# A change to a kernel

A Trainium2 kernel in raw Bass. Each change is traced through the code before it is run; then its result is given, and at the end why.

## The inputs

From the reference program:

~~~python
kernel_name = 'mk_seq_preln_d1_jaxref_r4_17151c'
_drawn_inputs = setup_inputs
def setup_inputs(seed: int=0):
    np.random.seed(seed)
    _w = jnp.asarray
    def _L0_attn_setup():
        import jax, jax.numpy as jnp
        import numpy as np
        DIM_MODEL = 512
        DQK = 64
        DV = 64
        NUM_HEADS = 32
        NUM_GROUPS = 8
        H_PER_G = NUM_HEADS // NUM_GROUPS
        ROPE_THETA = 10000.0
        RMS_EPS = 1e-06
        def _rope(x):
            d = x.shape[-1]
            s = x.shape[-2]
            inv_freq = 1.0 / ROPE_THETA ** (jnp.arange(0, d, 2, dtype=jnp.float32) / d)
            ang = jnp.arange(s, dtype=jnp.float32)[:, None] * inv_freq[None, :]
            cos, sin = (jnp.cos(ang), jnp.sin(ang))
            x1, x2 = (x[..., :d // 2], x[..., d // 2:])
            return jnp.concatenate([x1 * cos - x2 * sin, x2 * cos + x1 * sin], axis=-1)
        key = jax.random.key(seed)
        k1, k2, k3 = jax.random.split(key, 3)
        b, s = (2, 512)
        concat = NUM_HEADS * DQK + NUM_GROUPS * (DQK + DV)
        x = jax.random.normal(k1, (b, s, DIM_MODEL), dtype=jnp.float32)
        w_in = jax.random.normal(k2, (concat, DIM_MODEL), dtype=jnp.float32) * DIM_MODEL ** (-0.5)
        w_out = jax.random.normal(k3, (DIM_MODEL, NUM_HEADS * DV), dtype=jnp.float32) * (NUM_HEADS * DV) ** (-0.5)
        rms_w = jnp.ones((DIM_MODEL,), dtype=jnp.float32)
        return {'x': x, 'w_in': w_in, 'w_out': w_out, 'rms_w': rms_w}
    _L0_attn_in = _L0_attn_setup()
    def _L0_ffn_setup():
        import jax, jax.numpy as jnp
        import numpy as np
        D_MODEL = 512
        D_EXPERT = 2048
        EPS = 1e-08
        def ternary_quant(w):
            scale = jnp.mean(jnp.abs(w)) + EPS
            q = jnp.clip(jnp.round(w / scale), -1.0, 1.0) * scale
            return w + jax.lax.stop_gradient(q - w)
        key = jax.random.key(seed)
        k_x, k_up, k_gate, k_down = jax.random.split(key, 4)
        std_in = 1.0 / np.sqrt(D_MODEL)
        std_exp = 1.0 / np.sqrt(D_EXPERT)
        return {'x': jax.random.normal(k_x, (4, 512, D_MODEL), dtype=jnp.float32), 'W_up': jax.random.normal(k_up, (D_EXPERT, D_MODEL), dtype=jnp.float32) * std_in, 'W_gate': jax.random.normal(k_gate, (D_EXPERT, D_MODEL), dtype=jnp.float32) * std_in, 'W_down': jax.random.normal(k_down, (D_MODEL, D_EXPERT), dtype=jnp.float32) * std_exp}
    _L0_ffn_in = _L0_ffn_setup()
    _d = {'L0_attn_x': _L0_attn_in['x'], 'L0_attn_w_in': _L0_attn_in['w_in'], 'L0_attn_w_out': _L0_attn_in['w_out'], 'L0_attn_rms_w': _L0_attn_in['rms_w'], 'L0_ffn_W_up': _L0_ffn_in['W_up'], 'L0_ffn_W_gate': _L0_ffn_in['W_gate'], 'L0_ffn_W_down': _L0_ffn_in['W_down']}
    _x0 = _d['L0_attn_x']
    _d['L0_attn_x'] = jax.random.normal(jax.random.fold_in(jax.random.key(seed), 1), (1, 2048, 512), dtype=_x0.dtype)
    del _x0
    return _d
def setup_inputs(seed=0):
    import zlib
    import numpy as np
    out = dict(_drawn_inputs(seed))
    spreads = {'L0_attn_rms_w': (1.0, 0.6)}
    factors = {}
    for name, (base, spread) in spreads.items():
        noise = np.random.default_rng([zlib.crc32(name.encode()), seed]).standard_normal(out[name].shape)
        drawn = base * np.exp(spread * noise) if base else spread * noise
        out[name] = jnp.asarray(drawn.astype(out[name].dtype))
    for name, factor in factors.items():
        out[name] = (out[name] * factor).astype(out[name].dtype)
    return out
~~~

## The kernel

This version passes the check below. Parts that the changes do not touch are left out, as marked.

~~~python
import math
from contextlib import ExitStack
import numpy as np
import concourse.bass as bass
from concourse import mybir
F32 = mybir.dt.float32
F16 = mybir.dt.float16
ALU = mybir.AluOpType
ACT = mybir.ActivationFunctionType
AX = mybir.AxisListType
P = 128
S = 2048
D = 512
KT = D // P
TT = S // P
DH = 64
GROUPS = 8
HG = 4
GC = HG * DH + 2 * DH
C = HG * GROUPS * DH
CT = C // P
CHUNK = 512
TPC = CHUNK // P
NCH = S // CHUNK
E = 2048
ET = E // P
LN_EPS = 1e-5
RMS_EPS = 1e-6
Q_EPS = 1e-8
W_SCALE = 256.0
M_SCALE = 16.0
SCALE = DH ** -0.5
VW = DH + 1 + DH + 1
VU = 2 * DH + 1
def ternary_weights(nc, mats, tern_dram, scales_dram):
    N = D * E // P
    PIECE = 2048
    NP = N // PIECE
    with ExitStack() as ctx:
        sb = lambda name, shape, dt: ctx.enter_context(nc.sbuf_tensor(name, shape, dt))
        sem = lambda name: ctx.enter_context(nc.semaphore(name))
# ... lines 42 to 50 left out
        pt = ctx.enter_context(nc.psum_tensor("abs_psum", [P, 512], F32))
# ... lines 52 to 78 left out
        def _(act):
            for m in range(3):
                act.wait_ge(loaded[m], 16 * NP)
                for i in range(NP):
                    if m or i:
                        act.wait_ge(summed, m * NP + i)
                    nc.scalar.activation(junk[:, :], raw[:, m % 2, i * PIECE:(i + 1) * PIECE], ACT.Abs,
                                         accum_out=sums[:, m, i:i + 1]).then_inc(summed, 1)
        @block.tensor
        def _(pe):
            pe.wait_ge(ones_set, 1)
            for m in range(3):
                pe.wait_ge(totalled, m + 1)
                nc.tensor.matmul(pt[:, m:m + 1], ones[:, :], total[:, m:m + 1], start=True,
                                 stop=True).then_inc(spread, 1)
        @block.vector
        def _(dve):
            nc.vector.memset(ones[:, :], 1.0).then_inc(ones_set, 1)
            for m in range(3):
# ... lines 98 to 100 left out
                nc.vector.tensor_scalar(scale[:, m:m + 1], pt[:, m:m + 1], 1.0 / (D * E), Q_EPS,
                                        ALU.mult, ALU.add).then_inc(scaled, 1)
                dve.wait_ge(scaled, 3 * m + 1)
                nc.vector.tensor_scalar(half[:, m, 0:1], scale[:, m:m + 1], 0.5, None,
# ... lines 105 to 118 left out
def normalise(nc, x, rms_w, ident_dram, resid_dram, yh, yl):
    x_v = x[0].rearrange("(n p) d -> p n d", p=P)
    r_v = resid_dram.rearrange("(n p) d -> n p d", p=P)
    with ExitStack() as ctx:
        sb = lambda name, shape, dt: ctx.enter_context(nc.sbuf_tensor(name, shape, dt))
        sem = lambda name: ctx.enter_context(nc.semaphore(name))
        ident = sb("n_ident", [P, P], F32)
        rmsw = sb("rmsw", [P, D], F32)
        xin = sb("xin", [P, TT, D], F32)
        stats = sb("n_stats", [P, 2, 6], F32)
        mv = sb("n_mv", [P, 2, 2], F32)
        veps = sb("n_veps", [P, 2], F32)
        rstd = sb("n_rstd", [P, 2], F32)
        ln = sb("n_ln", [P, 2, D], F32)
        z = sb("n_z", [P, TT, D], F32)
        sq = sb("n_sq", [P, 2, D], F32)
        ssq = sb("n_ssq", [P, 2], F32)
# ... lines 136 to 139 left out
        pt = ctx.enter_context(nc.psum_tensor("n_pt", [P, 2, KT, P], F32))
# ... lines 141 to 159 left out
        def _(sp):
            sp.dma_start(ident[:, :], ident_dram).then_inc(const_in, 16)
            sp.dma_start(rmsw[:, :], rms_w.rearrange("(a d) -> a d", a=1).to_broadcast([P, D])).then_inc(const_in, 16)
            for c in range(NCH):
                tiles = slice(c * TPC, (c + 1) * TPC)
                sp.dma_start(xin[:, tiles, :], x_v[:, tiles, :]).then_inc(x_in[c], 16)
            for n in range(TT):
                sp.wait_ge(z_ready, n + 1)
                sp.dma_start(r_v[n], z[:, n, :]).then_inc(z_out, 16)
            sp.wait_ge(z_out, 16 * TT)
        @block.vector
        def _(dve):
            nc.vector.memset(mhalf[:, :], -0.5).then_inc(half_set, 1)
            def low_part(n):
                dve.wait_ge(hi_ready, n + 1)
                nc.vector.tensor_tensor(yl[:, :, n * P:(n + 1) * P], pt[:, n % 2], yh[:, :, n * P:(n + 1) * P],
                                        ALU.subtract).then_inc(lo_ready, 1)
            dve.wait_ge(const_in, 32)
            for n in range(TT):
                b = n % 2
                dve.wait_ge(x_in[n // TPC], 16)
# ... lines 181 to 187 left out
                dve.wait_ge(aggr, n + 1)
                nc.vector.tensor_scalar(veps[:, b:b + 1], mv[:, b, 1:2], LN_EPS, None, ALU.add).then_inc(var_ready, 1)
                if n:
                    low_part(n - 1)
# ... lines 192 to 194 left out
                dve.wait_ge(ln_ready, n + 1)
                nc.vector.tensor_tensor(z[:, n, :], xin[:, n, :], ln[:, b, :], ALU.add).then_inc(z_ready, 1)
                dve.wait_ge(rrms_ready, n + 1)
                if n >= 2:
                    dve.wait_ge(yt_ready, n - 1)
                nc.vector.scalar_tensor_tensor(y[:, b, :], ln[:, b, :], rrms[:, b:b + 1], rmsw[:, :],
                                               ALU.mult, ALU.mult).then_inc(y_ready, 1)
            low_part(TT - 1)
        @block.gpsimd
        def _(pool):
            pool.wait_ge(half_set, 1)
            for n in range(TT):
                b = n % 2
                pool.wait_ge(var_ready, n + 1)
                nc.gpsimd.tensor_tensor(rstd[:, b:b + 1], veps[:, b:b + 1], mhalf[:, :], ALU.pow).then_inc(rstd_ready, 1)
                pool.wait_ge(ssq_ready, n + 1)
                nc.gpsimd.tensor_scalar(meps[:, b:b + 1], ssq[:, b:b + 1], 1.0 / D, RMS_EPS, ALU.mult,
                                        ALU.add).then_inc(ms_ready, 1)
                pool.wait_ge(ms_ready, n + 1)
                nc.gpsimd.tensor_tensor(rrms[:, b:b + 1], meps[:, b:b + 1], mhalf[:, :], ALU.pow).then_inc(rrms_ready, 1)
        @block.scalar
        def _(act):
            def high_part(n):
                act.wait_ge(yt_ready, n + 1)
                nc.scalar.activation(yh[:, :, n * P:(n + 1) * P], pt[:, n % 2], ACT.Copy).then_inc(hi_ready, 1)
            for n in range(TT):
                b = n % 2
                if n:
# ... lines 223 to 226 left out
                nc.scalar.activation(sq[:, b, :], ln[:, b, :], ACT.Square,
                                     accum_out=ssq[:, b:b + 1]).then_inc(ssq_ready, 1)
            high_part(TT - 1)
        @block.tensor
        def _(pe):
            pe.wait_ge(const_in, 32)
            for n in range(TT):
                pe.wait_ge(y_ready, n + 1)
                if n >= 2:
                    pe.wait_ge(lo_ready, n - 1)
                for k in range(KT):
                    last = nc.tensor.transpose(pt[:, n % 2, k, :], y[:, n % 2, k * P:(k + 1) * P], ident[:, :])
                last.then_inc(yt_ready, 1)
UNITS = NCH * HG
KEY_TILES = [TPC * (u // HG + 1) for u in range(UNITS)]
FIRST_STEP = [sum(KEY_TILES[:u]) for u in range(UNITS + 1)]
STEPS = FIRST_STEP[UNITS]
PIECES = STEPS
PV_LAG = 4
RING = 8
RING32 = 5
SBANKS = 3
OUT_LAG = PV_LAG - 1
POOL_STEPS = [i for i in range(STEPS) if i % 5 in (1, 3)]
DVE_STEPS = [i for i in range(STEPS) if i not in POOL_STEPS]
def step_of(i):
    u = max(w for w in range(UNITS) if FIRST_STEP[w] <= i)
    return u, i - FIRST_STEP[u]
def first_query_tile(c, j):
    return max(0, j - TPC * c)
def score_bank(i):
    return i % SBANKS if i < STEPS - 1 else 1
def bank_before(i):
    return next(p for p in range(i - 1, i - 1 - 2 * SBANKS, -1) if score_bank(p % STEPS) == score_bank(i))
EXP_AHEAD = -min(bank_before(i) for i in range(SBANKS + 1))
def opening():
    out = [(None, ("proj", 0, t), []) for t in range(TPC)]
    out += [(None, ("turn", 0, 0, part), []) for part in range(HG + 1)]
    out += [(None, ("proj", 0, TPC + i), [(0, 0, i)]) for i in range(KEY_TILES[0])]
    out += [(None, ("mrow", 0, 0) if i == 2 else None, [(0, 1, i)]) for i in range(KEY_TILES[1])]
    return out
def slots():
    out = []
    for u in range(UNITS):
        c, n = u // HG, KEY_TILES[u]
        open_slots = [j for j in range(n) if j != 1]
        spaced = lambda items: {open_slots[i * len(open_slots) // len(items)]: item for i, item in enumerate(items)}
        ahead, chunk = divmod(c + 1, NCH)
        turns = [("turn", ahead, chunk, part) for part in range(HG + 1)]
        jobs = {}
        if u % HG == 0:
            jobs = spaced(turns[:3] if c == 0 else [("proj", ahead, TPC * chunk + t) for t in range(TPC)])
        elif u % HG == 1:
            jobs = spaced(turns[3:] if c == 0 else turns)
        elif u % HG == 2 and ahead:
            jobs = spaced([("proj", ahead, TPC + t) for t in range(TPC)])
        jobs[1] = ("mrow", *divmod(u + 1, UNITS))
        nxt, w = divmod(u + 2, UNITS)
# ... lines 285 to 289 left out
OPENING = opening()
SLOTS = slots()
JOBS = [job for _, job, _ in SLOTS if job]
OPENING_JOBS = [job for _, job, _ in OPENING if job]
W_SPLIT = {FIRST_STEP[10] + 3 * kt: kt for kt in range(KT)}
TURNS = NCH * (HG + 1)
def slot(part, n):
    return part[n] if 0 <= n < len(part) else (None, None, [])
def attention(nc, w_in_t, cos_dram, sin_dram, ident_dram, half_consts, attn_dram, yh, yl):
    w_v = w_in_t.rearrange("g (k p) n -> p g k n", p=P)
# ... lines 300 to 302 left out
    with ExitStack() as ctx:
        sb = lambda name, shape, dt: ctx.enter_context(nc.sbuf_tensor(name, shape, dt))
        sem = lambda name: ctx.enter_context(nc.semaphore(name))
        ident = sb("a_ident", [P, P], F32)
        consts = sb("a_consts", [P, 4, P], F16)
        ident16, big, mask_kq, mask_qk = (consts[:, i, :] for i in range(4))
        cos = sb("a_cos", [P, TT, DH], F32)
        sin = sb("a_sin", [P, TT, DH], F32)
        wraw = sb("wraw", [P, KT, GC], F32)
        wh = sb("wh", [P, KT, GC], F16)
        wl = sb("wl", [P, KT, GC], F16)
        proj = sb("proj", [P, 2, GC], F32)
        rope_a = sb("rope_a", [P, 2, HG + 1, DH], F32)
        rope_b = sb("rope_b", [P, 2, HG + 1, DH], F32)
        roped = sb("roped", [P, TPC, HG + 1, 2, DH], F32)
        k_hl = sb("k_hl", [P, 2, S], F16)
        k_h1 = sb("k_h1", [P, 2, S], F16)
        v = sb("v", [P, 2, TT, VW], F16)
        q_hh = sb("q_hh", [P, 2, HG, CHUNK], F16)
        q_lm = sb("q_lm", [P, 2, HG, CHUNK], F16)
# ... lines 323 to 333 left out
        ps = ctx.enter_context(nc.psum_tensor("a_ps", [P, 8, 512], F32))
        sbank = lambda i: ps[:, score_bank(i), :]
        mbank = lambda i: ps[:, 3 + i % 2, :]
        obank = ps[:, 5:7, :]
        misc = ps[:, 7, :]
# ... lines 339 to 346 left out
        proj_out = sem("proj_out")
        rope_parts = sem("rope_parts")
        v_high = sem("v_high")
        roped_ready = sem("roped_ready")
        turn_high = sem("turn_high")
        turn_low = sem("turn_low")
# ... lines 353 to 369 left out
        def wait_low(eng, g, i):
            if i in POOL_STEPS:
                eng.wait_ge(low_pool, g * len(POOL_STEPS) + POOL_STEPS.index(i) + 1)
            else:
                eng.wait_ge(low_dve, g * len(DVE_STEPS) + DVE_STEPS.index(i) + 1)
        @block.sync
        def _(sp):
# ... lines 377 to 379 left out
            sp.dma_start(sin[:, :, :], sin_v).then_inc(const_in, 16)
            load_w = lambda g: sp.dma_start(wraw[:, :, :], w_v[:, bass.ds(g, 1), :, :].rearrange("p a k n -> p (a k) n"))\
                .then_inc(w_loaded, 16)
            load_w(0)
# ... lines 384 to 394 left out
        def _(pe):
            pe.wait_ge(const_in, 64)
            pe.wait_ge(ones_set, 5)
            def group(g, par, part):
                jobs_before = 0 if part is OPENING else len(OPENING_JOBS) + g * len(JOBS)
                def shared_bank_free(k):
                    if k == 0 and part is OPENING:
                        return
                    before = OPENING_JOBS if part is OPENING else JOBS
                    kind, ahead, *arg = before[k - 1] if k else OPENING_JOBS[-1]
                    if kind == "proj":
                        pe.wait_ge(proj_out, (g + ahead) * TT + arg[0] + 1)
                    elif kind == "turn":
                        pe.wait_ge(turn_low, (g + ahead) * TURNS + (HG + 1) * arg[0] + arg[1] + 1)
                    else:
                        pe.wait_ge(mrow_ready, (g + ahead) * UNITS + arg[0] + 1 + 2)
                def project(k, ahead, t):
                    if t == 0:
                        pe.wait_ge(w_low, (g + ahead + 1) * KT)
                    shared_bank_free(k)
                    tok = slice(t * P, (t + 1) * P)
                    passes = [(yh, wh), (yh, wl), (yl, wh)]
                    for kt in range(KT):
                        for n, (a, b) in enumerate(passes):
                            last = nc.tensor.matmul(misc[:, 0:GC], a[:, kt, tok], b[:, kt, :],
                                                    start=(kt == 0 and n == 0), stop=(kt == KT - 1 and n == 2))
                    last.then_inc(misc_ready, 1)
                def turn(k, ahead, c, e):
                    pe.wait_ge(roped_ready, (g + ahead) * TT + TPC * (c + 1) + 2)
                    shared_bank_free(k)
                    for t in range(TPC):
                        last = nc.tensor.transpose(misc[:, t * P:(t + 1) * P],
                                                   roped[:, t, e].rearrange("p a d -> p (a d)"), ident[:, :])
                    last.then_inc(misc_ready, 1)
                def max_rows(k, ahead, u):
                    pe.wait_ge(m_ready, (g + ahead) * UNITS + u + 1)
                    shared_bank_free(k)
                    for t in range(TPC):
                        last = nc.tensor.transpose(misc16[:, t * P:(t + 1) * P], mpre[:, u % 2, t, :], ident16)
                    last.then_inc(misc_ready, 1)
                def max_piece(ahead, u, i):
                    c, h = divmod(u, HG)
                    t, kk = divmod(i, c + 1)
                    n = FIRST_STEP[u] + i
                    if h == 0 and i == 0:
                        pe.wait_ge(turn_high, (g + ahead) * TURNS + (HG + 1) * (c + 1))
                        pe.wait_ge(turn_low, (g + ahead) * TURNS + (HG + 1) * (c + 1))
# ... lines 442 to 464 left out
                def values(i):
# ... lines 466 to 471 left out
                    for t in range(first_query_tile(c, j), TPC):
                        o = obank[:, t // 2, (t % 2) * VW:(t % 2) * VW + VU]
                        nc.tensor.matmul(o, ph[:, i % RING, t * P:(t + 1) * P], v[:, par, j, 0:VU],
                                         start=(j == 0 and t % 2 == 0), stop=False, skip_group_check=True)
                        last = nc.tensor.matmul(o[:, 0:DH + 1], pl[:, i % RING, t * P:(t + 1) * P], v[:, par, j, 0:DH + 1],
                                                start=False, stop=(j == TPC * c + t), skip_group_check=True)
                    last.then_inc(pv_done, 1)
                k = 0
                for step, job, pieces in part:
                    if step is not None:
                        scores(step)
                    if step is not None and step >= PV_LAG:
                        values(step - PV_LAG)
                    for piece in pieces:
                        max_piece(*piece)
                    if job:
                        {"proj": project, "turn": turn, "mrow": max_rows}[job[0]](k, *job[1:])
                        k += 1
                if part is SLOTS:
                    for i in range(STEPS - PV_LAG, STEPS):
                        values(i)
# ... lines 493 to 497 left out
        def _(act):
            act.wait_ge(const_in, 64)
            act.wait_ge(ones_set, 5)
            def group(g, par, part):
                jobs_before = 0 if part is OPENING else len(OPENING_JOBS) + g * len(JOBS)
                def weights_high(ahead, kt):
                    if kt == 0:
                        act.wait_ge(w_loaded, (g + ahead + 1) * 16)
                    nc.scalar.activation(wh[:, kt, :], wraw[:, kt, :], ACT.Copy, scale=W_SCALE).then_inc(w_high, 1)
                def exps(i):
                    u, j = step_of(i)
                    r = first_query_tile(u // HG, j)
                    act.wait_ge(scores_ready, g * STEPS + i + 1)
                    if i >= RING:
                        act.wait_ge(pv_done, g * STEPS + i - RING + 1)
                    if i >= RING32:
                        wait_low(act, g, i - RING32)
                    s = sbank(i)[:, r * P:CHUNK]
                    nc.scalar.activation(p32[:, i % RING32, r * P:CHUNK], s, ACT.Exp, scale=SCALE)
                    nc.scalar.activation(ph[:, i % RING, r * P:CHUNK], s, ACT.Exp, scale=SCALE).then_inc(exp_done, 1)
                def job_out(k, kind, ahead, *arg):
                    act.wait_ge(misc_ready, jobs_before + k + 1)
                    side = par ^ ahead
                    if kind == "proj":
                        t, = arg
                        act.wait_ge(roped_ready, (g + ahead) * TT + t + 1)
                        nc.scalar.activation(proj[:, t % 2, :], misc[:, 0:GC], ACT.Copy,
                                             scale=1.0 / W_SCALE).then_inc(proj_out, 1)
                    elif kind == "turn":
                        c, e = arg
                        if e < HG:
                            nc.scalar.activation(q_hh[:, c % 2, e, :], misc, ACT.Copy).then_inc(turn_high, 1)
                        else:
                            cols = slice(c * CHUNK, (c + 1) * CHUNK)
                            nc.scalar.activation(k_h1[0:DH, side, cols], misc[0:DH, :], ACT.Copy)
                            nc.scalar.activation(k_hl[:, side, cols], misc, ACT.Copy).then_inc(turn_high, 1)
                    else:
                        c, h = divmod(arg[0], HG)
                        nc.scalar.activation(q_lm[DH:P, c % 2, h, :], misc16[DH:P, 0:CHUNK], ACT.Copy)\
                            .then_inc(mrow_ready, 1)
                def unit_out(u):
                    act.wait_ge(pv_done, g * STEPS + FIRST_STEP[u + 1])
                    act.wait_ge(o_norm, g * UNITS + u + 1)
                    nc.scalar.activation(osb[:, u % 2].rearrange("p (a t) w -> p a t w", a=2), o_read,
                                         ACT.Copy).then_inc(o_out, 1)
                if part is OPENING:
                    for kt in range(KT):
                        weights_high(0, kt)
                k = 0
                for n in range(len(part) + 1):
                    step = slot(part, n)[0]
                    if step is not None:
                        exps(step)
                        if step in W_SPLIT:
                            weights_high(1, W_SPLIT[step])
                        if step - OUT_LAG in FIRST_STEP[1:]:
                            unit_out(FIRST_STEP.index(step - OUT_LAG) - 1)
                    if job := slot(part, n - 1)[1]:
                        job_out(k, *job)
                        k += 1
                if part is SLOTS:
                    unit_out(UNITS - 1)
            group(0, 0, OPENING)
            with act.Fori(0, GROUPS // 2) as pair:
                for par in range(2):
                    group(pair * 2 + par, par, SLOTS)
        @block.vector
        def _(dve):
            nc.vector.memset(k_h1[DH:P, :, :], 0.0).then_inc(ones_set, 1)
            dve.wait_ge(ones_set, 1)
            nc.vector.memset(k_h1[DH:DH + 2, :, :], M_SCALE).then_inc(ones_set, 1)
            nc.vector.memset(v[:, :, :, :], 1.0).then_inc(ones_set, 1)
            nc.vector.memset(mpre[:, :, :, :], 0.0).then_inc(ones_set, 1)
            for n, (s, ahead) in enumerate(((roped_ready, 2), (maxs_used, 2), (mrow_ready, 2), (exp_done, EXP_AHEAD),
                                             (o_out, 1), (o_norm, 2), (o_stored[0], 16), (o_stored[1], 16))):
                nc.vector.memset(credit[:, n:n + 1], 0.0).then_inc(s, ahead)
            nc.vector.memset(credit[:, 15:16], 0.0).then_inc(ones_set, 1)
            dve.wait_ge(const_in, 64)
            def group(g, par, part):
                def weights_low(ahead, kt):
                    dve.wait_ge(w_high, (g + ahead) * KT + kt + 1)
                    nc.vector.scalar_tensor_tensor(wl[:, kt, :], wraw[:, kt, :], W_SCALE, wh[:, kt, :], ALU.mult,
                                                   ALU.subtract).then_inc(w_low, 1)
                def low_part(i):
                    u, j = step_of(i)
                    r = first_query_tile(u // HG, j)
                    cols = slice(r * P, CHUNK)
                    dve.wait_ge(exp_done, g * STEPS + i + 1 + EXP_AHEAD)
                    nc.vector.tensor_tensor(pl[:, i % RING, cols], p32[:, i % RING32, cols], ph[:, i % RING, cols],
                                            ALU.subtract).then_inc(low_dve, 1)
                def reduce_piece(ahead, u, i):
                    gg, c, n = g + ahead, u // HG, FIRST_STEP[u] + i
                    t, kk = divmod(i, c + 1)
                    width = CHUNK if kk < c else (t + 1) * P
                    dve.wait_ge(maxs_ready, gg * PIECES + n + 1)
                    nc.vector.reduce_max(mpart[:, u % 2, t, kk:kk + 1], mbank(n)[:, 0:width], AX.X)\
                        .then_inc(maxs_used, 1)
                    if i < KEY_TILES[u] - 1:
                        return
                    dve.wait_ge(maxs_used, gg * PIECES + n + 1 + 2)
                    nc.vector.reduce_max(mrow[:, u % 2, :], mpart[:, u % 2, :, 0:c + 1], AX.X).then_inc(m_done, 1)
                    dve.wait_ge(m_done, gg * UNITS + u + 1)
                    dve.wait_ge(mrow_ready, gg * UNITS + u + 1)
                    high, low = mpre[:, u % 2, :, DH:DH + 1], mpre[:, u % 2, :, DH + 1:DH + 2]
                    m = mrow[:, u % 2, :].unsqueeze(2)
                    nc.vector.tensor_scalar(high, m, -1.0 / M_SCALE, None, ALU.mult).then_inc(m_high, 1)
                    dve.wait_ge(m_high, gg * UNITS + u + 1)
                    nc.vector.scalar_tensor_tensor(low, m, -1.0 / M_SCALE, high, ALU.mult,
                                                   ALU.subtract).then_inc(m_ready, 1)
                def job_low(kind, ahead, *arg):
                    gg, side = g + ahead, par ^ ahead
                    if kind == "proj":
                        t, = arg
                        vp = proj[:, t % 2, (HG + 1) * DH:GC]
                        dve.wait_ge(proj_out, gg * TT + t + 1)
                        nc.vector.tensor_copy(v[:, side, t, 0:DH], vp).then_inc(v_high, 1)
                        dve.wait_ge(v_high, gg * TT + t + 1)
                        nc.vector.tensor_tensor(v[:, side, t, DH + 1:VU], vp, v[:, side, t, 0:DH], ALU.subtract)
                        dve.wait_ge(rope_parts, gg * TT + t + 1)
                        twice = lambda a: a[:, t % 2].unsqueeze(2).broadcast_to([P, HG + 1, 2, DH])
                        nc.vector.tensor_tensor(roped[:, t % TPC], twice(rope_a), twice(rope_b), ALU.add)\
                            .then_inc(roped_ready, 1)
                    elif kind == "turn":
                        c, e = arg
                        dve.wait_ge(turn_high, gg * TURNS + (HG + 1) * c + e + 1)
                        if e < HG:
                            nc.vector.tensor_tensor(q_lm[0:DH, c % 2, e, :], misc[0:DH, :],
                                                    q_hh[0:DH, c % 2, e, :], ALU.subtract).then_inc(turn_low, 1)
                        else:
                            cols = slice(c * CHUNK, (c + 1) * CHUNK)
                            nc.vector.tensor_tensor(k_hl[DH:P, side, cols], misc[DH:P, :], k_hl[DH:P, side, cols],
                                                    ALU.subtract).then_inc(turn_low, 1)
                def unit_reciprocal(u):
                    dve.wait_ge(o_out, g * UNITS + u + 1 + 1)
                    nc.vector.reciprocal(rden[:, u % 2, :].unsqueeze(2), osb[:, u % 2, :, DH:DH + 1])\
                        .then_inc(o_rden, 1)
                if part is OPENING:
                    for kt in range(KT):
                        weights_low(0, kt)
                for n in range(len(part) + 2):
                    step = slot(part, n - 1)[0]
                    if step is not None:
                        if step in DVE_STEPS:
                            low_part(step)
                        if step - OUT_LAG in FIRST_STEP[1:]:
                            unit_reciprocal(FIRST_STEP.index(step - OUT_LAG) - 1)
                        if step in W_SPLIT:
                            weights_low(1, W_SPLIT[step])
                    if job := slot(part, n - 2)[1]:
                        job_low(*job)
                    for piece in slot(part, n - 1)[2]:
                        reduce_piece(*piece)
                if part is SLOTS:
                    unit_reciprocal(UNITS - 1)
            group(0, 0, OPENING)
            with dve.Fori(0, GROUPS // 2) as pair:
                for par in range(2):
                    group(pair * 2 + par, par, SLOTS)
        @block.gpsimd
        def _(pool):
            pool.wait_ge(const_in, 64)
            pool.wait_ge(ones_set, 5)
            def group(g, par, part):
                def low_part(i):
                    u, j = step_of(i)
                    r = first_query_tile(u // HG, j)
                    cols = slice(r * P, CHUNK)
                    pool.wait_ge(exp_done, g * STEPS + i + 1 + EXP_AHEAD)
                    nc.gpsimd.tensor_tensor(pl[:, i % RING, cols], p32[:, i % RING32, cols], ph[:, i % RING, cols],
                                            ALU.subtract).then_inc(low_pool, 1)
                def rope(ahead, t):
                    b, half = t % 2, DH // 2
                    heads = proj[:, b, 0:(HG + 1) * DH].rearrange("p (h d) -> p h d", d=DH)
                    spread = lambda a, w: a.unsqueeze(1).broadcast_to([P, HG + 1, w])
                    pool.wait_ge(proj_out, (g + ahead) * TT + t + 1)
                    pool.wait_ge(roped_ready, (g + ahead) * TT + t + 1)
                    nc.gpsimd.tensor_tensor(rope_a[:, b], heads, spread(cos[:, t, :], DH), ALU.mult)
                    nc.gpsimd.tensor_tensor(rope_b[:, b, :, 0:half], heads[:, :, half:DH],
                                            spread(sin[:, t, 0:half], half), ALU.mult)
                    nc.gpsimd.tensor_tensor(rope_b[:, b, :, half:DH], heads[:, :, 0:half],
                                            spread(sin[:, t, half:DH], half), ALU.mult).then_inc(rope_parts, 1)
                def unit_normalise(u):
                    c, h = divmod(u, HG)
                    pool.wait_ge(o_out, g * UNITS + u + 1 + 1)
                    nc.gpsimd.tensor_tensor(osum[:, u % 2], osb[:, u % 2, :, 0:DH], osb[:, u % 2, :, DH + 1:VU],
                                            ALU.add).then_inc(o_sum, 1)
                    pool.wait_ge(o_sum, g * UNITS + u + 1)
                    pool.wait_ge(o_rden, g * UNITS + u + 1)
                    if h == 0:
                        pool.wait_ge(o_stored[c % 2], g * (16 * NCH // 2) + 16 * (c // 2 + 1))
                    nc.gpsimd.tensor_tensor(onorm[:, c % 2, :, h, :], osum[:, u % 2],
                                            rden[:, u % 2, :].unsqueeze(2).broadcast_to([P, TPC, DH]),
                                            ALU.mult).then_inc(o_norm, 1)
                for n in range(len(part) + 1):
                    step = slot(part, n - 1)[0]
                    if step is not None:
                        if step in POOL_STEPS:
                            low_part(step)
                        if step - OUT_LAG in FIRST_STEP[1:]:
                            unit_normalise(FIRST_STEP.index(step - OUT_LAG) - 1)
                    if (job := slot(part, n - 1)[1]) and job[0] == "proj":
                        rope(*job[1:])
                if part is SLOTS:
                    unit_normalise(UNITS - 1)
            group(0, 0, OPENING)
            with pool.Fori(0, GROUPS // 2) as pair:
                for par in range(2):
                    group(pair * 2 + par, par, SLOTS)
def feed_forward(nc, w_out_t, ident_dram, attn_dram, resid_dram, tern_dram, scales_dram, out):
    w_v = w_out_t.rearrange("(k p) n -> p k n", p=P)
    a_v = attn_dram.rearrange("(n p) c -> p n c", p=P)
    r_v = resid_dram.rearrange("(n p) d -> p n d", p=P)
    o_v = out[0].rearrange("(n p) d -> p n d", p=P)
    with ExitStack() as ctx:
        sb = lambda name, shape, dt: ctx.enter_context(nc.sbuf_tensor(name, shape, dt))
        sem = lambda name: ctx.enter_context(nc.semaphore(name))
        ident = sb("f_ident", [P, P], F32)
        mhalf = sb("f_mhalf", [P, 1], F32)
        credit = sb("f_credit", [P, 16], F32)
        scale = sb("f_scale", [P, 3], F32)
        sgd = sb("f_sgd", [P, 1], F32)
        wraw = sb("f_wraw", [P, 2, D], F32)
        wh = sb("f_wh", [P, CT, D], F16)
        wl = sb("f_wl", [P, CT, D], F16)
        up = sb("f_up", [P, KT, E], F16)
        gate = sb("f_gate", [P, KT, E], F16)
        down = sb("f_down", [P, ET, D], F16)
        att = sb("f_att", [P, 2, C], F32)
        ath = sb("f_ath", [P, CT, P], F16)
        atl = sb("f_atl", [P, CT, P], F16)
        z = sb("f_z", [P, TPC, D], F32)
        x2 = sb("f_x2", [P, TPC, D], F32)
        stats = sb("f_stats", [P, 6], F32)
        mv = sb("f_mv", [P, 2], F32)
        veps = sb("f_veps", [P, 1], F32)
        rstd = sb("f_rstd", [P, 1], F32)
        ln = sb("f_ln", [P, D], F32)
        xh = sb("f_xh", [P, KT, CHUNK], F16)
        xl = sb("f_xl", [P, KT, CHUNK], F16)
        silu = sb("f_silu", [P, 2, CHUNK], F32)
        hid = sb("f_hid", [P, 2, CHUNK], F32)
        hh = sb("f_hh", [P, ET, CHUNK], F16)
        hl = sb("f_hl", [P, ET, CHUNK], F16)
        res = sb("f_res", [P, 2, D], F32)
        ps = ctx.enter_context(nc.psum_tensor("f_ps", [P, 8, 512], F32))
        tbank = lambda i: ps[:, i % 2, :]
        ybank = ps[:, 2, :]
        ubank = lambda i: ps[:, 3 + i % 2, :]
        gbank = lambda i: ps[:, 5 + i % 2, :]
        dbank = ps[:, 7, :]
        const_in = sem("f_const_in")
        w_in = [sem(f"f_w_in{i}") for i in range(2)]
        w_high = sem("f_w_high")
        w_low = sem("f_w_low")
        half_set = sem("f_half_set")
        sgd_ready = sem("f_sgd_ready")
        att_in = [sem(f"f_att_in{i}") for i in range(2)]
        z_in = sem("f_z_in")
        turned = sem("f_turned")
        t_high = sem("f_t_high")
        t_low = sem("f_t_low")
        y_ready = sem("f_y_ready")
        x2_ready = sem("f_x2_ready")
        stat = sem("f_stat")
        aggr = sem("f_aggr")
        var_ready = sem("f_var_ready")
        rstd_ready = sem("f_rstd_ready")
        ln_ready = sem("f_ln_ready")
        up_ready = sem("f_up_ready")
        gate_ready = sem("f_gate_ready")
        silu_ready = sem("f_silu_ready")
        hid_ready = sem("f_hid_ready")
        h_high = sem("f_h_high")
        h_low = sem("f_h_low")
        down_ready = sem("f_down_ready")
        res_ready = sem("f_res_ready")
        res_out = [sem(f"f_res_out{i}") for i in range(2)]
        credits = sem("f_credits")
        block = ctx.enter_context(nc.Block())
        BANKS = CT // 4 + 1
        T_AHEAD = 2 * BANKS - CT // 4 + 1
        @block.sync
        def _(sp):
            sp.dma_start(ident[:, :], ident_dram).then_inc(const_in, 16)
            sp.dma_start(scale[:, :], scales_dram).then_inc(const_in, 16)
            sp.dma_start(up[:, :, :], tern_dram[0].rearrange("p (k n) -> p k n", k=KT)).then_inc(const_in, 16)
            sp.dma_start(gate[:, :, :], tern_dram[1].rearrange("p (k n) -> p k n", k=KT)).then_inc(const_in, 16)
            sp.dma_start(down[:, :, :], tern_dram[2].rearrange("p (k n) -> p k n", k=ET)).then_inc(const_in, 16)
            for k in range(CT):
                if k >= 2:
                    sp.wait_ge(w_low, k - 1)
                sp.dma_start(wraw[:, k % 2, :], w_v[:, k, :]).then_inc(w_in[k % 2], 16)
            sp.wait_ge(credits, 1)
            with sp.Fori(0, NCH) as c:
                sp.wait_ge(res_ready, c * TPC + 1)
                sp.dma_start(z[:, :, :], r_v[:, bass.ds(c * TPC, TPC), :]).then_inc(z_in, 16)
                for t in range(TPC):
                    sp.wait_ge(t_low, (c * TPC + t - 2) * BANKS + CT // 4 + T_AHEAD)
                    sp.dma_start(att[:, t % 2, :], a_v[:, bass.ds(c * TPC + t, 1), :].rearrange("p a c -> p (a c)"))\
                      .then_inc(att_in[t % 2], 16)
                for t in range(TPC):
                    sp.wait_ge(res_ready, c * TPC + t + 2)
                    sp.dma_start(o_v[:, bass.ds(c * TPC + t, 1), :].rearrange("p a d -> p (a d)"), res[:, t % 2, :])\
                      .then_inc(res_out[t % 2], 16)
            for s in res_out:
                sp.wait_ge(s, 16 * TT // 2 + 16)
        @block.tensor
        def _(pe):
            pe.wait_ge(const_in, 80)
            pe.wait_ge(credits, 1)
            pe.wait_ge(w_low, CT)
            with pe.Fori(0, NCH) as c:
                for t in range(TPC):
                    pe.wait_ge(att_in[t % 2], c * 32 + 16 * (t // 2 + 1))
                    for q in range(CT // 4):
                        n = t * BANKS + q
                        pe.wait_ge(t_low, c * (TPC * BANKS) + n - 1 + T_AHEAD)
# ... lines 815 to 819 left out
                    for k in range(CT):
                        for n, (a, b) in enumerate([(ath, wh), (ath, wl), (atl, wh)]):
                            last = nc.tensor.matmul(ybank, a[:, k, :], b[:, k, :], start=(k == 0 and n == 0),
                                                    stop=(k == CT - 1 and n == 2))
                    last.then_inc(y_ready, 1)
                    n = t * BANKS + CT // 4
# ... lines 826 to 830 left out
                for e in range(ET):
                    cols = slice(e * P, (e + 1) * P)
                    pe.wait_ge(silu_ready, c * ET + e + 1)
                    for k in range(KT):
                        for x in (xh, xl):
                            last = nc.tensor.matmul(ubank(e), up[:, k, cols], x[:, k, :], start=(k == 0 and x is xh),
                                                    stop=(k == KT - 1 and x is xl))
                    last.then_inc(up_ready, 1)
                    pe.wait_ge(hid_ready, c * ET + e + 1)
                    for k in range(KT):
                        for x in (xh, xl):
                            last = nc.tensor.matmul(gbank(e), gate[:, k, cols], x[:, k, :], start=(k == 0 and x is xh),
                                                    stop=(k == KT - 1 and x is xl))
                    last.then_inc(gate_ready, 1)
                pe.wait_ge(h_low, (c + 1) * ET + 2)
                for t in range(TPC):
                    pe.wait_ge(res_ready, c * TPC + t + 1)
                    for e in range(ET):
                        for h in (hh, hl):
                            last = nc.tensor.matmul(dbank, h[:, e, t * P:(t + 1) * P], down[:, e, :],
                                                    start=(e == 0 and h is hh), stop=(e == ET - 1 and h is hl))
                    last.then_inc(down_ready, 1)
        @block.scalar
# ... lines 854 to 880 left out
        def _(dve):
# ... lines 882 to 892 left out
            with dve.Fori(0, NCH) as c:
                def split_low(n, out_l, high):
                    dve.wait_ge(t_high, c * (TPC * BANKS) + n + 1)
                    nc.vector.tensor_tensor(out_l, tbank(n).rearrange("p (k n) -> p k n", k=4), high,
                                            ALU.subtract).then_inc(t_low, 1)
                dve.wait_ge(z_in, c * 16 + 16)
                for t in range(TPC):
# ... lines 900 to 903 left out
                    nc.vector.scalar_tensor_tensor(x2[:, t, :], ybank, 1.0 / W_SCALE, z[:, t, :], ALU.mult,
                                                   ALU.add).then_inc(x2_ready, 1)
                    dve.wait_ge(x2_ready, i + 1)
                    nc.vector.bn_stats(stats[:, :], x2[:, t, :]).then_inc(stat, 1)
# ... lines 908 to 910 left out
                    dve.wait_ge(aggr, i + 1)
                    nc.vector.tensor_scalar(veps[:, :], mv[:, 1:2], LN_EPS, None, ALU.add).then_inc(var_ready, 1)
                    dve.wait_ge(rstd_ready, i + 1)
                    nc.vector.tensor_scalar(ln[:, :], x2[:, t, :], mv[:, 0:1], rstd[:, :], ALU.subtract,
# ... lines 915 to 922 left out
                for t in range(TPC):
# ... lines 924 to 926 left out
                    nc.vector.scalar_tensor_tensor(res[:, t % 2, :], dbank, sgd[:, :], x2[:, t, :], ALU.mult,
                                                   ALU.add).then_inc(res_ready, 1)
        @block.gpsimd
        def _(pool):
            pool.wait_ge(half_set, 1)
            pool.wait_ge(credits, 1)
            with pool.Fori(0, NCH) as c:
                for t in range(TPC):
                    pool.wait_ge(var_ready, c * TPC + t + 1)
                    nc.gpsimd.tensor_tensor(rstd[:, :], veps[:, :], mhalf[:, :], ALU.pow).then_inc(rstd_ready, 1)
                for e in range(ET):
                    pool.wait_ge(h_high, c * ET + e + 1)
                    nc.gpsimd.tensor_tensor(hl[:, e, :], hid[:, e % 2, :], hh[:, e, :], ALU.subtract).then_inc(h_low, 1)
def build(nc, x, w_in_t, w_out_t, rms_w, up_t, gate_t, down_t, cos, sin, ident, half_consts, out):
    resid = nc.dram_tensor("resid_scratch", (S, D), F32, kind="Internal").ap()
    attn = nc.dram_tensor("attn_scratch", (S, C), F32, kind="Internal").ap()
    tern = [nc.dram_tensor(f"tern_scratch{m}", (P, D * E // P), F16, kind="Internal").ap() for m in range(3)]
    scales = nc.dram_tensor("scales_scratch", (P, 3), F32, kind="Internal").ap()
    mats = [w.rearrange("(k p) n -> p k n", p=P) for w in (up_t, gate_t, down_t)]
    ternary_weights(nc, mats, tern, scales)
    with nc.sbuf_tensor("yh", [P, KT, S], F16) as yh, nc.sbuf_tensor("yl", [P, KT, S], F16) as yl:
        normalise(nc, x, rms_w, ident, resid, yh, yl)
        attention(nc, w_in_t, cos, sin, ident, half_consts, attn, yh, yl)
    feed_forward(nc, w_out_t, ident, attn, resid, tern, scales, out)
def shape_constants():
    inv_freq = (np.float32(1.0) / np.float32(10000.0) ** (np.arange(0, DH, 2, dtype=np.float32) / np.float32(DH)))
    ang = np.arange(S, dtype=np.float32)[:, None] * inv_freq.astype(np.float32)[None, :]
    cos, sin = np.cos(ang).astype(np.float32), np.sin(ang).astype(np.float32)
    big = np.float16(30000.0)
    key, query = np.arange(P)[:, None], np.arange(P)[None, :]
    half = np.stack([np.eye(P), np.eye(P) * big, np.where(key > query, -big, 0), np.where(query > key, -big, 0)], axis=1)
    return (np.concatenate([cos, cos], 1), np.concatenate([-sin, sin], 1), np.eye(P, dtype=np.float32),
            half.astype(np.float16))
def kernel(L0_attn_x, L0_attn_w_in, L0_attn_w_out, L0_attn_rms_w, L0_ffn_W_up, L0_ffn_W_gate, L0_ffn_W_down):
# ... lines 961 to 975 left out
    args = [nc.dram_tensor(n, a.shape, mybir.dt.from_np(a.dtype), kind="ExternalInput").ap() for n, a in arrays.items()]
    out = nc.dram_tensor("out", (1, S, D), F32, kind="ExternalOutput").ap()
# ... lines 978 to 980 left out
~~~

## The check

Each version is built for the chip and then run in the instruction-level simulator with its race detector on. The run must end, and the outputs must be finite and agree with the reference within bounds. A version can fail by a data race, a semaphore race, a deadlock, NaN or inf, wrong values, a read of memory that it has not written, or a refusal by the build. The simulator fills memory that was never written with NaN and refuses most reads of bytes that still belong to an earlier tile. The race detector takes semaphore waits and drains, with what follows from them, as order. Queue order serves between TensorE's matmuls and transposes, except in the row-tile case below; on another engine it does not order a compute instruction's write after an earlier compute instruction's read, whatever the distance. It also counts as data races, when nothing orders them, two engines on one PSUM bank and 32-partition quadrant, reads included; two matmuls from different row tiles of one tiling mode into one bank and quadrant; and two Pool instructions in which different Q7 cores both read or both write the same 16 partitions, the cores being counted from each operand's start partition. A wait on an engine's compute instruction covers its earlier compute instructions. Most reads of SBUF or PSUM bytes last written under another tensor's name are refused, padding included.

## Change 1, to the kernel above

~~~diff
--- before.py
+++ after.py
@@ -613,10 +613,6 @@
                         nc.vector.tensor_copy(v[:, side, t, 0:DH], vp).then_inc(v_high, 1)
                         dve.wait_ge(v_high, gg * TT + t + 1)
                         nc.vector.tensor_tensor(v[:, side, t, DH + 1:VU], vp, v[:, side, t, 0:DH], ALU.subtract)
-                        dve.wait_ge(rope_parts, gg * TT + t + 1)
-                        twice = lambda a: a[:, t % 2].unsqueeze(2).broadcast_to([P, HG + 1, 2, DH])
-                        nc.vector.tensor_tensor(roped[:, t % TPC], twice(rope_a), twice(rope_b), ALU.add)\
-                            .then_inc(roped_ready, 1)
                     elif kind == "turn":
                         c, e = arg
                         dve.wait_ge(turn_high, gg * TURNS + (HG + 1) * c + e + 1)
@@ -627,6 +623,11 @@
                             cols = slice(c * CHUNK, (c + 1) * CHUNK)
                             nc.vector.tensor_tensor(k_hl[DH:P, side, cols], misc[DH:P, :], k_hl[DH:P, side, cols],
                                                     ALU.subtract).then_inc(turn_low, 1)
+                def rope_sum(ahead, t):
+                    dve.wait_ge(rope_parts, (g + ahead) * TT + t + 1)
+                    twice = lambda a: a[:, t % 2].unsqueeze(2).broadcast_to([P, HG + 1, 2, DH])
+                    nc.vector.tensor_tensor(roped[:, t % TPC], twice(rope_a), twice(rope_b), ALU.add)\
+                        .then_inc(roped_ready, 1)
                 def unit_reciprocal(u):
                     dve.wait_ge(o_out, g * UNITS + u + 1 + 1)
                     nc.vector.reciprocal(rden[:, u % 2, :].unsqueeze(2), osb[:, u % 2, :, DH:DH + 1])\
@@ -634,7 +635,9 @@
                 if part is OPENING:
                     for kt in range(KT):
                         weights_low(0, kt)
-                for n in range(len(part) + 2):
+                for n in range(len(part) + 3):
+                    if (job := slot(part, n - 3)[1]) and job[0] == "proj":
+                        rope_sum(*job[1:])
                     step = slot(part, n - 1)[0]
                     if step is not None:
                         if step in DVE_STEPS:
@@ -689,14 +692,14 @@
                                             rden[:, u % 2, :].unsqueeze(2).broadcast_to([P, TPC, DH]),
                                             ALU.mult).then_inc(o_norm, 1)
                 for n in range(len(part) + 1):
+                    if (job := slot(part, n - 1)[1]) and job[0] == "proj":
+                        rope(*job[1:])
                     step = slot(part, n - 1)[0]
                     if step is not None:
                         if step in POOL_STEPS:
                             low_part(step)
                         if step - OUT_LAG in FIRST_STEP[1:]:
                             unit_normalise(FIRST_STEP.index(step - OUT_LAG) - 1)
-                    if (job := slot(part, n - 1)[1]) and job[0] == "proj":
-                        rope(*job[1:])
                 if part is SLOTS:
                     unit_normalise(UNITS - 1)
             group(0, 0, OPENING)
~~~

### Trace

1. The diff, hunk by hunk.
 - Hunk 1: `job_low`'s "proj" branch loses the `rope_parts` wait and the `roped[:, t % TPC]` add with its `roped_ready` increment.
 - Hunk 2: the same wait and add become `rope_sum(ahead, t)`.
 - Hunk 3: the DVE loop runs to `len(part) + 3`, and `rope_sum` for slot n-3 opens iteration n. `job_low` stays at slot n-2.
 - Hunk 4: on Pool, `rope` for slot n-1 moves from the end of iteration n to its front, ahead of `low_part(step)` and `unit_normalise`.
 - Touched: proj, rope_a, rope_b, roped, v; semaphores rope_parts, roped_ready, proj_out. Shapes and indices are unchanged.

2. Slot positions. OPENING has proj 0..3 in slots 0..3, turns in 4..8, proj 4..7 in 9..12, and one mrow in slot 15; its length is 17. The tail of `slots` is left out (after `nxt, w = ...`), but the jobs are printed. Unit 4 (8 tiles, open slots 0,2,3,4,5,6,7) puts proj 8..11 at 0,2,4,6. Unit 5 puts its turns at 0,2,3,5,6. Unit 8 (12 tiles) has proj at open indices 0,2,5,8, that is slots 0,3,6,9. Units 12 and 14 (16 tiles) use open indices 0,3,7,11, that is slots 0,4,8,12. Unit 15 has no proj.

3. Is every sum still issued once? The last proj of OPENING is slot 12, so its sum comes at n=15, within range(20). In SLOTS the last is unit 14 slot 12, far before the end. A proj in the final slot would need n = len+2, which the new range includes. `slot` returns (None, None, []) past the end, so the extra trip adds nothing. `job` is reassigned by `if job := slot(part, n - 2)[1]` before `job_low(*job)`. Counts of roped_ready and rope_parts per group are unchanged.

4. Does ACT's wait deadlock against the later sum? `act.wait_ge(roped_ready, (g + ahead) * TT + t + 1)` with credit 2 needs sum(t-2). Opening: ACT handles proj 2 (slot 2) at n=3, needing sum(0). DVE issues sum(0) at the front of n=3, after n=2's `job_low` of proj 0, which needs only proj_out 1. Then n=4 has sum(1) and job_low(2); n=5 has sum(2) and job_low(3); n=6 has sum(3) and then the first turn.
 Tightest later case: proj 6 in slot 11. ACT at n=12 needs sum(4), at the front of DVE n=12. DVE's n=11 needs proj_out 4 and the max piece of slot 10, both already issued without proj_out 6. PE's slot 12 project waits for proj_out 6 and then gets it. No cycle there.

5. Does PE's turn deadlock? `pe.wait_ge(roped_ready, (g + ahead) * TT + TPC * (c + 1) + 2)` needs four sums of the chunk. Opening: PE is at slot 4, while sum(3) is at DVE n=6, whose predecessors need only slots 0..3. SLOTS, unit 4 into 5: the last proj is relative slot 6, the turn is slot 8, the sum is the front of n=9. Before it, DVE n=8 needs pieces of slot 7 and proj_out of slot 6; PE issued all their inputs by slot 7. ACT's proj_out for slot 6 comes after exps(7), also available. Had the sum stood after `low_part` of n=9, it would have depended on exps of slot 8; it stands before, and scores(8) precedes the turn on PE anyway. Closed.

6. Can Pool's earlier rope block something ACT needs first? At Pool n, rope of slot n-1 waits for ACT's job_out at ACT n, which follows exps(n) and possibly unit_out. Pool has finished its low parts only to n-2. exps(n) asks `wait_low(act, g, i - RING32)`, low(n-5), and pv_done through n-8. PE's scores(n) stands behind values(n-5), which needs low(n-5). A score bank is reused after three steps, so it needs an exp before n. unit_out at step n = F+3 waits for values(F-1) = values(n-4), needing low(n-4). All are at most n-2. With n=8, Pool has low(6) behind it and ACT asks for at most low(4).
 unit_out also waits for `o_norm ... u + 1` with credit 2, hence normalise(u-2), long issued. The swapped unit_normalise at the same iteration is not needed. DVE low parts are also ahead: DVE's sum at its front concerns slot n-3, already past proj_out.

7. Can `rope_sum` wait on a Pool rope that waits on DVE? rope(t) needs proj_out t and sum(t-2). Sum(t) waits for rope(t); sum(t-2) precedes it on DVE. The chain falls strictly in t. `job_low(t)` has already waited for proj_out t before sum(t).

8. Buffer reuse of proj[:, t % 2]. ACT writes tile t+2 after sum(t). Readers of tile t are Pool's three multiplies, covered by rope_parts before the sum, and DVE's two v instructions. Does roped_ready still cover the low v subtract, which carries no increment? job_low(t) is issued in iteration s+2 and sum(t) in s+3, so the sum is later on DVE and a wait on it covers the subtract. Also sum(t) precedes job_low(t+1), since it opens the iteration. Yes.

9. rope_a and rope_b: `pool.wait_ge(roped_ready, ... t + 1)` places rope(t) after sum(t-2), the last reader of that side. The sum's wait for the third multiply covers the earlier two. The front-of-loop neighbours on Pool touch p32, ph, pl, osb, osum, rden and onorm, disjoint from these, and all operands start at partition 0.

10. roped[:, t % TPC]: opening sum(4) overwrites tile 0 at n=12. The chunk 0 turns ended in slot 8, whose job_low at n=10 waited for turn_high, which ACT raises after misc_ready from the transposes. Reads are therefore ordered before the write, and the sum is later than before. In unit 14, sum of proj (1,4) similarly follows the turns of unit 13. Chunk 1 of the next group is turned in its units 0 and 1, before its unit 4 projects.

11. v and its readers. The lines opening `values` are left out. The v writes keep their place, and PE's turn wait covers every sum of the chunk, hence the v writes before them. The other side's v is written in units 12 and 14, as earlier. The W_SPLIT steps on wh/wl depend on misc_ready and w_high, not on the sum's position.

12. Semaphores: roped_ready is still raised by DVE alone and rope_parts by Pool alone, in t order; no clear is touched. The operands and engines of the moved instructions are identical, so no new hardware rule applies, and no space is added.

13. Weighing: no fault was found. The riskiest access is ACT's overwrite of proj while the uncounted v low subtract may still read it. `act.wait_ge(roped_ready, (g + ahead) * TT + t + 1)` closes it, because the sum follows that subtract on DVE. The riskiest wait is PE's turn for four sums, closed by the sum standing at the front of iteration n. The forecast is a pass.

Verdict before the run: it passes the check (chance of passing: 93 in 100).

### Result

The version passed the check.

## Why change 1 passed

A near version deadlocked:

~~~text
DeadlockException: Deadlock detected!
simulate(): machine quiescent with 23 timeline(s) still parked — deadlock:
  core 0 I-11763: parked on SemWait { wait: SyncWait { sync_type: semaphore, id: 144, ant_name: Some("turn_high"), wait_mode: sem_ge_imm, wait_value: Some(1), wait_reg: None }, receive_overhead_ns: 7 }
  core 0 I-14320: parked on SemWait { wait: SyncWait { sync_type: semaphore, id: 140, ant_name: Some("proj_out"), wait_mode: sem_ge_imm, wait_value: Some(5), wait_reg: None }, receive_overhead_ns: 8 }
[cut]
~~~

From that version to this one:

~~~diff
--- before.py
+++ after.py
@@ -637,4 +637,6 @@
                         weights_low(0, kt)
                 for n in range(len(part) + 3):
+                    if (job := slot(part, n - 3)[1]) and job[0] == "proj":
+                        rope_sum(*job[1:])
                     step = slot(part, n - 1)[0]
                     if step is not None:
@@ -647,6 +649,4 @@
                     if job := slot(part, n - 2)[1]:
                         job_low(*job)
-                    if (job := slot(part, n - 3)[1]) and job[0] == "proj":
-                        rope_sum(*job[1:])
                     for piece in slot(part, n - 1)[2]:
                         reduce_piece(*piece)
~~~

The tightest point is the opening. Slots 0 to 3 hold proj 0 to 3, and slot 4 holds the first turn. PE's `turn` waits for `roped_ready` at `TPC * (c + 1) + 2`, which is 6: two credits and four sums. The fourth sum (slot 3) and the DVE's `job_low` for that turn (slot 4) both fall in DVE iteration n=6. The passing version puts `rope_sum(*job[1:])` at the front, so the sum is issued before `dve.wait_ge(turn_high, ...)`.

The near version puts it after `job_low(*job)`. The DVE then parks on `turn_high` 1, as the message shows. That count comes from ACT only after PE's transposes, PE needs the fourth sum, and the sum stands behind the parked wait. The other printed wait, `proj_out` 5, is likely Pool's rope of proj 4 in slot 9: proj 4 stands behind the turns on PE. It is a consequence, not the cause.

The deciding rule comes from the code, borne out by the message: each engine's waits hold back what follows on its queue, so a producer may not follow a wait that depends on its own output. `proj` and the uncounted `v` subtract stay safe because the sum remains later on the DVE than that subtract.

On a chip. No chip run of this version is shown, and a pass in the simulator leaves that open.

The trace in hindsight. The forecast was right. Step 5 decided it: it counts four sums, places the fourth at n=6 and finds only slots 0 to 3 ahead of it. It tests the sum against `low_part` but not against the slot 4 `job_low` of the same iteration, the neighbour that deadlocks; step 4 does list that order ("n=6 has sum(3) and then the first turn") without saying that it matters. Step 6 is false at one point: "A score bank is reused after three steps". `score_bank` gives the last step, 159, bank 1, last used by step 157, so two steps; its order still holds. Step 6's bank-wait and step 11's `values` arguments lean partly on left-out lines. The pass settles both for the simulator, along with the doubts on `proj` reuse and on Pool's earlier rope.

To carry over. When a counted producer moves to a later iteration of a software-pipelined queue, list the other waits that now share its iteration. At the tightest slot spacing, check that none placed before it depends on the producer's own count.
